# A change to a kernel

A Trainium2 kernel in Tile for eight cores. Each change is traced through the code before it is run; then its result is given, and at the end why.

## The inputs

From the reference program:

~~~python
kernel_name = 'mk_xattn_seq_d2_seqx_r4_44d6f7'
~~~

The reference program's inputs, by name, type and shape, before any split over the cores:

~~~text
x: bfloat16 [2, 512, 320]
ctx_768: bfloat16 [2, 1024, 192]
L0_xattn_Wq: bfloat16 [320, 320]
L0_xattn_Wk: bfloat16 [192, 320]
L0_xattn_Wv: bfloat16 [192, 320]
L0_xattn_Wq_ca: bfloat16 [4, 320]
L0_xattn_Wk_ca: bfloat16 [192, 320]
L0_xattn_Wv_ca: bfloat16 [192, 320]
L0_xattn_Wout: bfloat16 [320, 320]
L0_xattn_b_out: bfloat16 [320]
L1_xattn_n1_g: bfloat16 [320]
L1_xattn_n1_b: bfloat16 [320]
L1_xattn_q1: bfloat16 [320, 320]
L1_xattn_k1: bfloat16 [320, 320]
L1_xattn_v1: bfloat16 [320, 320]
L1_xattn_o1_w: bfloat16 [320, 320]
L1_xattn_o1_b: bfloat16 [320]
L1_xattn_n2_g: bfloat16 [320]
L1_xattn_n2_b: bfloat16 [320]
L1_xattn_q2: bfloat16 [320, 320]
L1_xattn_k2: bfloat16 [192, 320]
L1_xattn_v2: bfloat16 [192, 320]
L1_xattn_o2_w: bfloat16 [320, 320]
L1_xattn_o2_b: bfloat16 [320]
L1_xattn_n3_g: bfloat16 [320]
L1_xattn_n3_b: bfloat16 [320]
L1_xattn_ff_w1: bfloat16 [320, 2560]
L1_xattn_ff_b1: bfloat16 [2560]
L1_xattn_ff_w2: bfloat16 [1280, 320]
L1_xattn_ff_b2: bfloat16 [320]
~~~

## The kernel

This version passes the check below.

~~~python
import numpy as np
import ml_dtypes
from concourse import bass, mybir
from concourse.kernels.custom_comms.operand import DstId, remote_transfer
from concourse.libnrt import (
    PhysicalAddress,
    get_dma_mask_from_physical,
    logical_to_physical_core_id,
)
BF = mybir.dt.bfloat16
F32 = mybir.dt.float32
ACT = mybir.ActivationFunctionType
ALU = mybir.AluOpType
POOL = mybir.EngineType.Pool
EPS = 1e-5
CW = 51
def input_shard_spec():
    return {}
def _phys(node4):
    return [logical_to_physical_core_id(lg, node4, trn_type="TRN2") for lg in range(128)]
def _bf(a):
    return np.ascontiguousarray(np.asarray(a, np.float32).astype(ml_dtypes.bfloat16))
def _ap(base, *dims):
    return bass.AP(base.tensor, base.offset, [base.ap[0], *[list(d) for d in dims]])
def kernel(tc, ins, outs):
    nc = tc.nc
    out = outs[0]
    V, A, PE, G, SP = nc.vector, nc.scalar, nc.tensor, nc.gpsimd, nc.sync
    I = {k: v for k, v in ins.items()}
    W0 = lambda n: I["L0_xattn_" + n]
    W1 = lambda n: I["L1_xattn_" + n]
    idx = np.linspace(0, 191, 512).astype(np.int64)
    gat = np.zeros((4, CW, 128), np.float32)
    for q in range(4):
        for r in range(128):
            gat[q, idx[128 * q + r] - 47 * q, r] = 1.0
    msk = np.zeros((128, 4), np.float32)
    for p in range(128):
        msk[p, (p // 16) % 4] = 1.0
    c_gat = nc.inline_tensor(_bf(gat.reshape(4 * CW, 128)), "c_gat")
    c_id = nc.inline_tensor(_bf(np.eye(128)), "c_id")
    msk2 = np.zeros((128, 6), np.float32)
    msk2[:, 0:4] = msk
    for p in range(80):
        msk2[p, 4 + p // 40] = 1.0
    c_msk = nc.inline_tensor(_bf(msk2), "c_msk")
    pid = SP.partition_id()
    batch = pid // 4
    quad = pid % 4
    from contextlib import ExitStack
    with ExitStack() as st:
        wp = st.enter_context(tc.sbuf_pool(name="wp", bufs=1))
        kp = st.enter_context(tc.sbuf_pool(name="kp", bufs=2))
        pp = st.enter_context(tc.sbuf_pool(name="pp", bufs=4))
        psS = st.enter_context(tc.psum_pool(name="psS", bufs=2))
        psO = st.enter_context(tc.psum_pool(name="psO", bufs=2))
        psM = st.enter_context(tc.psum_pool(name="psM", bufs=2))
        def wt(name, shape, dt=BF):
            return wp.tile(shape, dt, name=name)
        xf = I["x"][:].flatten_outer_dims()
        cf = I["ctx_768"][:].flatten_outer_dims()
        ident = wt("ident", [128, 128])
        A.dma_start(out=ident[:], in_=c_id[:, :])
        apid = A.partition_id()
        aquad = apid % 4
        xb = wt("xb", [128, 4, 320])
        SP.dma_start(out=xb[:], in_=xf[bass.ds(batch * 512, 512), :].rearrange("(c p) d -> p c d", p=128))
        ctx = wt("ctx", [128, 8, 192])
        SP.dma_start(out=ctx[:], in_=cf[bass.ds(batch * 1024, 1024), :].rearrange("(p c) d -> p c d", p=128))
        cat = wt("cat", [4, CW])
        SP.dma_start(out=cat[:], in_=cf[bass.ds(batch * 1024 + 1020, 4), bass.ds(quad * 47, CW)])
        wqca = wt("wqca", [4, 320])
        A.dma_start(out=wqca[:], in_=W0("Wq_ca")[:])
        mask = wt("mask", [128, 6])
        A.dma_start(out=mask[:], in_=c_msk[:, :])
        def slc(name, src, p, k):
            t = wt(name, [p, k, 80])
            A.dma_start(out=t[:], in_=src[:, bass.ds(aquad * 80, 80)].rearrange("(c p) n -> p c n", p=p))
            return t
        wks = slc("wks", W0("Wk"), 96, 2)
        wqs = slc("wqs", W0("Wq"), 80, 4)
        wvs = slc("wvs", W0("Wv"), 96, 2)
        wkp = wt("wkp", [96, 2, 2, 64])
        wqp = wt("wqp", [80, 4, 2, 64])
        G.memset(wkp[:], 0.0)
        G.memset(wqp[:], 0.0)
        def ld192(eng, name, src, pad=0):
            t = wt(name, [96, 2, 320 + pad])
            eng.dma_start(out=t[:, :, 0:320], in_=src[:].rearrange("(c p) n -> p c n", p=96))
            return t
        def ld320(eng, name, src, n=320, pad=0):
            t = wt(name, [128, 3, n + pad])
            eng.dma_start(out=t[:, 0:2, 0:n], in_=src[0:256, :].rearrange("(c p) n -> p c n", p=128))
            eng.dma_start(out=t[0:64, 2, 0:n], in_=src[256:320, :])
            return t
        def ldrow(eng, name, src, n=320):
            t = wt(name, [1, n])
            eng.dma_start(out=t[:], in_=src[:].unsqueeze(0))
            return t
        wq = ld320(SP, "wq", W0("Wq"))
        wkca = ld192(SP, "wkca", W0("Wk_ca"))
        wvca = ld192(SP, "wvca", W0("Wv_ca"))
        wout = ld320(SP, "wout", W0("Wout"))
        gt = wt("gt", [CW, 128])
        SP.dma_start(out=gt[:], in_=c_gat[bass.ds(quad * CW, CW), :])
        b_out = ldrow(SP, "b_out", W0("b_out"))
        xr = wt("xr", [64, 2, 320])
        SP.dma_start(out=xr[:], in_=xf[bass.ds(pid * 128, 128), :].rearrange("(h p) d -> p h d", p=64))
        ctxo = wt("ctxo", [128, 2, 192])
        SP.dma_start(out=ctxo[:], in_=cf[bass.ds(batch * 1024 + quad * 256, 256), :].rearrange("(p c) d -> p c d", p=128))
        k2 = ld192(SP, "k2", W1("k2"), 64)
        v2 = ld192(SP, "v2", W1("v2"))
        lnv = wt("lnv", [6, 320])
        for i, n in enumerate(("n1_g", "n1_b", "n2_g", "n2_b", "n3_g", "n3_b")):
            SP.dma_start(out=lnv[i : i + 1, :], in_=W1(n)[:].unsqueeze(0))
        k1 = ld320(SP, "k1", W1("k1"), pad=64)
        v1 = ld320(SP, "v1", W1("v1"))
        q1 = ld320(SP, "q1", W1("q1"), pad=64)
        o1 = ld320(SP, "o1", W1("o1_w"))
        o1b = ldrow(SP, "o1b", W1("o1_b"))
        q2 = ld320(SP, "q2", W1("q2"), pad=64)
        o2 = ld320(SP, "o2", W1("o2_w"))
        o2b = ldrow(SP, "o2b", W1("o2_b"))
        w1 = ld320(SP, "w1", W1("ff_w1"), 2560)
        SP.dma_start(out=w1[64:65, 2, :], in_=W1("ff_b1")[:].unsqueeze(0))
        w2 = wt("w2", [128, 10, 320])
        SP.dma_start(out=w2[:], in_=W1("ff_w2")[:].rearrange("(c p) n -> p c n", p=128))
        fb2 = ldrow(SP, "fb2", W1("ff_b2"))
        def dup_tail(w):
            kn = w.shape[1]
            if kn == 2:
                G.tensor_copy(out=w[:, :, 320:384], in_=w[:, :, 256:320])
            else:
                G.tensor_copy(out=w[:, 0:2, 320:384], in_=w[:, 0:2, 256:320])
                G.tensor_copy(out=w[0:64, 2, 320:384], in_=w[0:64, 2, 256:320])
        ones = wt("ones", [1, 64])
        G.memset(ones[:], 1.0)
        rall = wt("rall", [128, 64], F32)
        G.memset(rall[:], 1.0)
        nhalf = wt("nhalf", [64, 1], F32)
        G.memset(nhalf[:], -0.5)
        v0a = wt("v0a", [128, 8, 2, 41])
        G.memset(v0a[:, :, :, 40:41], 1.0)
        v2o = wt("v2o", [128, 2, 10, 33])
        G.memset(v2o[:, :, :, 32:33], 1.0)
        k2o = wt("k2o", [128, 3, 256])
        xa = wt("xa", [128, 4, 8, 41])
        G.memset(xa[:, :, :, 40:41], 1.0)
        cva = wt("cva", [4, 8, 41])
        G.memset(cva[:, :, 40:41], 1.0)
        vs = [wt("vs%d" % h, [64, 10, 33]) for h in range(2)]
        ks = [wt("ks%d" % h, [128, 64, 3]) for h in range(2)]
        hT = [[wt("hT%d_%d" % (s, h), [128, 3, 64]) for h in range(2)] for s in range(3)]
        for h in range(2):
            G.memset(vs[h][:, :, 32:33], 1.0)
            G.memset(hT[2][h][64:65, 2, :], 1.0)
        ypay = [wt("ypay%d" % h, [64, 324]) for h in range(2)]
        for h in range(2):
            G.memset(ypay[h][:, 320:324], 0.0)
        kall = [wt("kall%d" % h, [128, 4, 192]) for h in range(2)]
        vall = [wt("vall%d" % h, [128, 2, 330]) for h in range(2)]
        orv = [wt("orv%d" % h, [64, 4, 80]) for h in range(2)]
        k2r = wt("k2r", [128, 4, 768])
        v2r = wt("v2r", [128, 4, 660])
        ybuf = wt("ybuf", [128, 8, 324])
        G.memset(ybuf[:], 0.0)
        cc = st.enter_context(
            tc.collective(
                replica_groups=[list(range(8))],
                shared_outs=[t[:] for t in (*kall, *vall, *orv, k2r, v2r, ybuf)],
                sems=8,
            )
        )
        same = _phys(0) == _phys(1)
        narm = 128 if same else 512
        def peers(arm, dests, per):
            ph = _phys(arm.node_id_4 & 1)
            lg = arm.logical % 128
            base = lg - lg % 8
            me = ph[lg]
            taken, res = 0, []
            for d in dests:
                pd = ph[base + d]
                free = get_dma_mask_from_physical(me, pd) & ~taken
                es = [e for e in range(16) if free >> e & 1][:per]
                assert len(es) == per
                m = sum(1 << e for e in es)
                taken |= m
                res.append((DstId(rid=arm.pa.rid, pnc=PhysicalAddress.from_phys(pd).pnc), m))
            return res
        passed = cc.remote_sem_update_broadcast(cc.sems[4]).ins
        def flat(t):
            return t.rearrange("p a b -> p (a b)") if len(t.shape) == 3 else t
        def send_group(sem, per, build, acquire):
            for arm in tc.SwitchCoreId([POOL], n=narm):
                r = arm.logical % 8
                tr = []
                lo = r - r % 4
                for d, (dst, m) in enumerate(peers(arm, range(lo, lo + 4), 4)):
                    es = [e for e in range(16) if m >> e & 1]
                    pieces = build(r % 4, d)
                    n = 4 // len(pieces)
                    for i, (src, to) in enumerate(pieces):
                        mk = sum(1 << e for e in es[n * i : n * i + n])
                        tr.append(remote_transfer(dst_ids=[dst], dma_engine_mask=mk, remote_sem=cc.sems[sem].sem,
                                                  src=src, dst=to))
                cc.remote_dma_fused(tr)
            cc.wait_inc(cc.sems[sem], 16, acquire=acquire)
        def send_kv(h):
            def build(r, d):
                hb = 64 * (r % 2)
                return [(flat(ks[h][:]), kall[h][:, r, :]), (flat(vs[h][:]), vall[h][hb : hb + 64, r // 2, :])]
            send_group(h, 2, build, [kall[h][:], vall[h][:]])
        def send_o(h):
            def build(r, d):
                return [(on0[h][64 * (d % 2) : 64 * (d % 2) + 64, d // 2, :], orv[h][:, r, :])]
            send_group(5 + h, 4, build, [orv[h][:]])
        def send_k2():
            def build(r, d):
                return [(flat(k2o[:]), k2r[:, r, :]), (v2o[:].rearrange("p c t d -> p (c t d)"), v2r[:, r, :])]
            send_group(7, 2, build, [k2r[:], v2r[:]])
        def send_y(h):
            for arm in tc.SwitchCoreId([POOL], n=narm):
                r = arm.logical % 8
                [(dst, m)] = peers(arm, [0], 8)
                cc.remote_dma_fused([
                    remote_transfer(dst_ids=[dst], dma_engine_mask=m, remote_sem=cc.sems[2 + h].sem,
                                    src=ypay[h][:], dst=ybuf[64 * h : 64 * h + 64, r, :])
                ])
                if r == 0:
                    cc.wait_inc(cc.sems[2 + h], 64, acquire=[ybuf[:]])
        def M(shape, dt=F32, name="M"):
            return psM.tile(shape, dt, name="M")
        def dup(base, n, step=160, cnt=64):
            return _ap(base, (step, 2), (1, cnt))
        def mm(o, l, r, start, stop, **kw):
            return PE.matmul(o, lhsT=l, rhs=r, start=start, stop=stop, **kw)
        nl = [0]
        def rcp(src, p):
            n = int(np.prod(src.shape[1:]))
            r = rall[0:p, nl[0] : nl[0] + n]
            nl[0] += n
            if len(src.shape) == 3:
                r = r.rearrange("p (a b) -> p a b", a=src.shape[1])
            V.reciprocal(out=r, in_=src)
            return r
        KC = ((0, 128), (1, 128), (2, 64))
        def bd(name, ps, n):
            t = wt(name, [80, 4, 2, n])
            for i in range(2):
                V.tensor_scalar(out=t[:, :, i, :], in0=ps, scalar1=mask[0:80, 4 + i : 5 + i], scalar2=None, op0=ALU.mult)
            return t
        V.tensor_copy(out=wkp[:, :, :, 0:40], in_=wks[:].rearrange("p c (h d) -> p c h d", h=2))
        V.tensor_copy(out=wqp[:, :, :, 0:40], in_=wqs[:].rearrange("p c (h d) -> p c h d", h=2))
        xbT = wt("xbT", [80, 4, 512])
        for t in range(4):
            ps = M([80, 512], BF)
            for c in range(4):
                PE.transpose(ps[:, c * 128 : (c + 1) * 128], xb[:, c, 80 * t : 80 * t + 80], ident[:])
            if t % 2 == 0:
                A.copy(out=xbT[:, t, :], in_=ps[:])
            else:
                V.tensor_copy(out=xbT[:, t, :], in_=ps[:])
        ps = M([80, 4, CW])
        for t in range(4):
            mm(ps[:, t, :], wqca[:, 80 * t : 80 * t + 80], cat[:], True, True)
        qc = bd("qc", ps[:], CW)
        G.tensor_copy(out=xa[:, :, :, 0:40], in_=xb[:].rearrange("p c (h d) -> p c h d", h=8))
        ctxT = wt("ctxT", [96, 2, 1024])
        def ctx_tr(hf):
            for k in range(2):
                ps = M([96, 512], BF)
                for c in range(4):
                    PE.transpose(ps[:, c * 128 : (c + 1) * 128], ctx[:, hf * 4 + c, 96 * k : 96 * k + 96], ident[:])
                if k == 0:
                    V.tensor_copy(out=ctxT[:, k, hf * 512 : hf * 512 + 512], in_=ps[:])
                else:
                    A.copy(out=ctxT[:, k, hf * 512 : hf * 512 + 512], in_=ps[:])
        ctx_tr(0)
        q0T = wt("q0T", [128, 512])
        ps = M([128, 512])
        for t in range(4):
            mm(ps[:], wqp[:, t].rearrange("p h d -> p (h d)"), xbT[:, t, :], t == 0, t == 3)
        V.tensor_copy(out=q0T[:], in_=ps[:])
        k0T = wt("k0T", [128, 1024])
        def k0proj(hf):
            ps = M([128, 512])
            for k in range(2):
                mm(ps[:], wkp[:, k].rearrange("p h d -> p (h d)"), ctxT[:, k, hf * 512 : hf * 512 + 512], k == 0, k == 1)
            V.tensor_copy(out=k0T[:, hf * 512 : hf * 512 + 512], in_=ps[:])
        def v0proj(hf):
            ps = M([128, 4, 80])
            for c in range(4):
                for k in range(2):
                    mm(ps[:, c, :], ctxT[:, k, (hf * 4 + c) * 128 : (hf * 4 + c + 1) * 128], wvs[:, k, :], k == 0, k == 1)
            V.tensor_copy(out=v0a[:, 4 * hf : 4 * hf + 4, :, 0:40], in_=ps[:].rearrange("p c (h d) -> p c h d", h=2))
        k0proj(0)
        S40 = 40.0**-0.5
        Oca = psO.tile([CW, 8, 41], F32, name="O")
        for g in range(2):
            S = psS.tile([128, 2, 512], F32, name="S")
            for c in range(2):
                for t in range(4):
                    mm(S[:, c, t * 2 * CW : (t + 1) * 2 * CW], xbT[:, t, (2 * g + c) * 128 : (2 * g + c + 1) * 128],
                       qc[:, t].rearrange("p i q -> p (i q)"), True, True)
            P = pp.tile([128, 2, 8 * CW], BF, name="Pc")
            A.activation(P[:], S[:, :, 0 : 8 * CW], ACT.Exp, scale=S40)
            for c in range(2):
                for hd in range(8):
                    mm(Oca[:, hd, :], P[:, c, hd * CW : (hd + 1) * CW], xa[:, 2 * g + c, hd, :],
                       g == 0 and c == 0 and hd == 0, g == 1 and c == 1, skip_group_check=True)
        def norm_ca(O, name):
            rc = rcp(O[:, :, 40], CW)
            hs = wt(name, [CW, 320])
            V.tensor_tensor(out=hs[:].rearrange("p (h d) -> p h d", h=8), in0=O[:, :, 0:40],
                            in1=rc.unsqueeze(2).to_broadcast([CW, 8, 40]), op=ALU.mult)
            return hs
        O0 = [None, None]
        on0 = [wt("on0_%d" % h, [128, 2, 80]) for h in range(2)]
        q0v = q0T[:].rearrange("p (r h q) -> p r h q", r=4, h=2)
        def l0_group(h, g):
            S = psS.tile([128, 2, 512], F32, name="S")
            for c in range(2):
                for hd in range(2):
                    mm(S[:, hd, c * 256 : (c + 1) * 256], k0T[64 * hd : 64 * hd + 40, (2 * g + c) * 128 : (2 * g + c + 1) * 128],
                       q0v[64 * hd : 64 * hd + 40, :, h, :], True, True)
            P = pp.tile([128, 2, 512], BF, name="P")
            A.activation(P[:], S[:], ACT.Exp, scale=S40)
            if O0[h] is None:
                O0[h] = psO.tile([128, 2, 2, 41], F32, name="O")
            n = 128 if g < 2 else 127
            for c in range(2):
                for b in range(2):
                    for hd in range(2):
                        mm(O0[h][:, b, hd, :], P[0:n, hd, c * 256 + b * 128 : c * 256 + b * 128 + 128], v0a[0:n, 2 * g + c, hd, :],
                           g == 0 and c == 0 and b == 0 and hd == 0, g == 3 and c == 1, skip_group_check=True)
        def l0_done(h):
            rc = rcp(O0[h][:, :, :, 40], 128)
            V.tensor_tensor(out=on0[h][:].rearrange("p b (h d) -> p b h d", h=2), in0=O0[h][:, :, :, 0:40],
                            in1=rc.unsqueeze(3).to_broadcast([128, 2, 2, 40]), op=ALU.mult)
            send_o(h)
        def tr64(src, dt=BF):
            ps = M([128, 3, 64], BF)
            for c, n in KC:
                PE.transpose(ps[0:n, c, :], src[:, c * 128 : c * 128 + n], ident[0:64, 0:64])
            OT = kp.tile([128, 3, 64], BF, name="OT")
            V.tensor_copy(out=OT[:, 0:2, :], in_=ps[:, 0:2, :])
            V.tensor_copy(out=OT[0:64, 2, :], in_=ps[0:64, 2, :])
            return OT
        def o_norm(O, npair, d, h):
            rc = rcp(O[:, :, 2 * d], 128)
            On = kp.tile([64, npair, 2, d], BF, name="On")
            for i in range(2):
                sl = slice(64 * i, 64 * i + 64)
                V.tensor_tensor(out=On[:, :, i, :], in0=O[sl, :, i * d : (i + 1) * d],
                                in1=rc[sl].unsqueeze(2).to_broadcast([64, npair, d]), op=ALU.mult)
            return tr64(On[:].rearrange("p t i d -> p (t i d)"))
        def o_proj(OT, w, brow, extra, resid, name, h):
            ps = M([64, 320])
            mm(ps[:], ones[0:1, :], brow[:], True, False)
            if extra is not None:
                mm(ps[:], extra[0], extra[1], False, False)
            for c, n in KC:
                mm(ps[:], OT[0:n, c, :], w[0:n, c, :], False, c == 2)
            x = wt("%s%d" % (name, h), [64, 320], F32)
            V.tensor_tensor(out=x[:], in0=ps[:], in1=resid, op=ALU.add)
            return x
        def lnorm(x, s, h):
            bs = kp.tile([64, 6], F32, name="bs")
            V.bn_stats(out=bs[:], in_=x[:])
            ag = kp.tile([64, 2], F32, name="ag")
            V.bn_aggr(out=ag[:], in_=bs[:])
            ve = kp.tile([64, 1], F32, name="ve")
            V.tensor_scalar(out=ve[:], in0=ag[:, 1:2], scalar1=EPS, scalar2=None, op0=ALU.add)
            rs = kp.tile([64, 1], F32, name="rs")
            G.tensor_tensor(out=rs[:], in0=ve[:], in1=nhalf[:], op=ALU.pow)
            z = kp.tile([64, 320], BF, name="z")
            V.tensor_scalar(out=z[:], in0=x[:], scalar1=ag[:, 0:1], scalar2=rs[:], op0=ALU.subtract, op1=ALU.mult)
            ps = M([128, 3, 64], BF)
            for c, n in KC:
                PE.transpose(ps[0:n, c, :], z[:, c * 128 : c * 128 + n], ident[0:64, 0:64])
            for c, n in KC:
                V.tensor_scalar(out=hT[s][h][0:n, c, :], in0=ps[0:n, c, :], scalar1=lnT[0:n, c, 2 * s : 2 * s + 1],
                                scalar2=lnT[0:n, c, 2 * s + 1 : 2 * s + 2], op0=ALU.mult, op1=ALU.add)
            return hT[s][h]
        def qkT(w, hs):
            ps = M([128, 3, 64])
            for u in range(3):
                for c, n in KC:
                    mm(ps[:, u, :], w[0:n, c, 128 * u : 128 * u + 128], hs[0:n, c, :], c == 0, c == 2)
            return ps
        def qbd(ps):
            qb = kp.tile([128, 3, 4, 64], BF, name="qb")
            for u in range(3):
                V.tensor_tensor(out=qb[:, u], in0=ps[:, u, :].unsqueeze(1).to_broadcast([128, 4, 64]),
                                in1=mask[:, 0:4].unsqueeze(2).to_broadcast([128, 4, 64]), op=ALU.mult)
            return qb
        def l1_main(O, qb, kfn, vfn, first, last):
            S = psS.tile([128, 2, 512], F32, name="S")
            for u in range(2):
                for j in range(2):
                    mm(S[:, j, u * 256 : (u + 1) * 256], kfn(64 * j, u),
                       qb[64 * j : 64 * j + 64, u].rearrange("p s q -> p (s q)"), True, True)
            P = pp.tile([128, 2, 512], BF, name="P")
            A.activation(P[:], S[:], ACT.Exp, scale=0.25)
            for j in range(2):
                for u in range(2):
                    for s in range(2):
                        o = u * 256 + s * 128
                        p = 4 * u + 2 * j + s
                        mm(O[:, p, :], P[:, j, o : o + 128], vfn(p), first and j == 0 and u == 0 and s == 0, last,
                           skip_group_check=True)
        def l1_tail(O, qb, kfns, vfns, last):
            n = len(kfns)
            w = 256 * (n // 2)
            S = psS.tile([128, 2, 512], F32, name="S")
            for c in range(n):
                b = 64 * (c % 2)
                mm(S[:, c % 2, (c // 2) * 256 : (c // 2) * 256 + 256], kfns[c](b, 2),
                   qb[b : b + 64, 2].rearrange("p s q -> p (s q)"), True, True)
            P = pp.tile([128, 2, 512], BF, name="P")
            A.activation(P[:, :, 0:w], S[:, :, 0:w], ACT.Exp, scale=0.25)
            for c in range(n):
                for s in range(2):
                    o = (c // 2) * 256 + s * 128
                    mm(O[:, 8 + s, :], P[:, c % 2, o : o + 128], vfns[c](8 + s), False, last and c == n - 1,
                       skip_group_check=True)
        v0proj(0)
        l0_group(0, 0)
        ctx_tr(1)
        k0proj(1)
        def caTr(hs, name):
            t = wt(name, [128, 3, CW])
            ps = M([128, 3, 64], BF)
            for c, n in KC:
                PE.transpose(ps[0:n, c, 0:CW], hs[:, c * 128 : c * 128 + n], ident[0:CW, 0:CW])
            V.tensor_copy(out=t[:, 0:2, :], in_=ps[:, 0:2, 0:CW])
            V.tensor_copy(out=t[0:64, 2, :], in_=ps[0:64, 2, 0:CW])
            return t
        caT = caTr(norm_ca(Oca, "cahs1"), "caT")
        l0_group(0, 1)
        v0proj(1)
        ps = M([80, 4, CW])
        for t in range(4):
            for c, n in KC:
                mm(ps[:, t, :], wq[0:n, c, 80 * t : 80 * t + 80], caT[0:n, c, :], c == 0, c == 2)
        q2c = bd("q2c", ps[:], CW)
        k2cT = wt("k2cT", [80, 4, 4])
        tok = [_ap(ctxT[:, k, 4 * 128 + 127 : 4 * 128 + 128], (128, 4)) for k in range(2)]
        ps = M([80, 4, 4])
        for t in range(4):
            for k in range(2):
                mm(ps[:, t, :], wkca[:, k, 80 * t : 80 * t + 80], tok[k], k == 0, k == 1)
        V.tensor_copy(out=k2cT[:], in_=ps[:])
        ps = M([4, 320])
        for k in range(2):
            mm(ps[:], tok[k], wvca[:, k, :], k == 0, k == 1)
        V.tensor_copy(out=cva[:, :, 0:40], in_=ps[:].rearrange("p (h d) -> p h d", h=8))
        S = psS.tile([128, 2, 512], F32, name="S")
        for t in range(4):
            mm(S[0:4, 0, t * 2 * CW : (t + 1) * 2 * CW], k2cT[:, t, :], q2c[:, t].rearrange("p i q -> p (i q)"), True, True)
        P2 = wt("P2", [4, 8 * CW])
        A.activation(P2[:], S[0:4, 0, 0 : 8 * CW], ACT.Exp, scale=S40)
        O2 = psM.tile([CW, 8, 41], F32, name="M")
        for hd in range(8):
            mm(O2[:, hd, :], P2[:, hd * CW : (hd + 1) * CW], cva[:, hd, :], hd == 0, True, skip_group_check=True)
        ca2T = caTr(norm_ca(O2, "cahs2"), "ca2T")
        ps = M([CW, 320])
        for c, n in KC:
            mm(ps[:], ca2T[0:n, c, :], wout[0:n, c, :], c == 0, c == 2)
        caW = wt("caW", [CW, 320])
        V.tensor_copy(out=caW[:], in_=ps[:])
        l0_group(0, 2)
        l0_group(0, 3)
        l0_done(0)
        dup_tail(k2)
        ctoT = wt("ctoT", [96, 2, 256])
        ps = M([96, 2, 256], BF)
        for k in range(2):
            for c in range(2):
                PE.transpose(ps[:, k, c * 128 : c * 128 + 128], ctxo[:, c, 96 * k : 96 * k + 96], ident[:])
        V.tensor_copy(out=ctoT[:], in_=ps[:])
        for us in ((0, 1), (2,)):
            ps = M([128, 2, 256])
            for i, u in enumerate(us):
                for k in range(2):
                    mm(ps[:, i, :], k2[:, k, 128 * u : 128 * u + 128], ctoT[:, k, :], k == 0, k == 1)
            V.tensor_copy(out=k2o[:, us[0] : us[-1] + 1, :], in_=ps[:, 0 : len(us), :])
        for c in range(2):
            ps = M([128, 320])
            for k in range(2):
                mm(ps[:], ctoT[:, k, c * 128 : (c + 1) * 128], v2[:, k, :], k == 0, k == 1)
            V.tensor_copy(out=v2o[:, c, :, 0:32], in_=ps[:].rearrange("p (t d) -> p t d", t=10))
        lnT = wt("lnT", [128, 3, 6], F32)
        ps = M([128, 3, 6], BF)
        for c, n in KC:
            PE.transpose(ps[0:n, c, :], lnv[:, c * 128 : c * 128 + n], ident[0:6, 0:6])
        V.tensor_copy(out=lnT[:, 0:2, :], in_=ps[:, 0:2, :])
        V.tensor_copy(out=lnT[0:64, 2, :], in_=ps[0:64, 2, :])
        for w in (k1, q1, q2):
            dup_tail(w)
        def chainA(h):
            OT = tr64(flat(orv[h][:]))
            x1 = o_proj(OT, wout, b_out, (gt[:, 64 * h : 64 * h + 64], caW[:]), xr[:, h, :], "x1", h)
            hs = lnorm(x1, 0, h)
            pk = qkT(k1, hs)
            V.tensor_copy(out=ks[h][:].rearrange("p q u -> p u q"), in_=pk[:])
            ps = M([64, 320])
            for c, n in KC:
                mm(ps[:], hs[0:n, c, :], v1[0:n, c, :], c == 0, c == 2)
            V.tensor_copy(out=vs[h][:, :, 0:32], in_=ps[:].rearrange("p (t d) -> p t d", t=10))
            send_kv(h)
            qb = qbd(qkT(q1, hs))
            return x1, qb
        X1, QB1 = [None, None], [None, None]
        for g in range(4):
            l0_group(1, g)
        l0_done(1)
        X1[0], QB1[0] = chainA(0)
        X1[1], QB1[1] = chainA(1)
        send_k2()
        O1 = [psO.tile([128, 10, 33], F32, name="O") for _ in range(2)]
        def kself(kh, c):
            def f(base, u):
                return _ap(kall[kh][base : base + 64, 2 * c, u : u + 1], (3, 128))
            return f
        def vself(kh, c):
            return lambda p: vall[kh][:, c, p * 33 : (p + 1) * 33]
        def selfpart(qh, kh, first, last):
            for c in range(2):
                l1_main(O1[qh], QB1[qh], kself(kh, c), vself(kh, c), first and c == 0, False)
            l1_tail(O1[qh], QB1[qh], [kself(kh, c) for c in range(2)], [vself(kh, c) for c in range(2)], last)
        selfpart(0, 0, True, False)
        selfpart(1, 0, True, False)
        selfpart(0, 1, False, True)
        def chainB(h):
            OT = o_norm(O1[h], 10, 16, h)
            x2 = o_proj(OT, o1, o1b, None, X1[h][:], "x2", h)
            hs = lnorm(x2, 1, h)
            return x2, qbd(qkT(q2, hs))
        X2, QB2 = [None, None], [None, None]
        X2[0], QB2[0] = chainB(0)
        selfpart(1, 1, False, True)
        X2[1], QB2[1] = chainB(1)
        def kx(c):
            def f(base, u):
                return k2r[base : base + 64, c // 2, u * 256 + (c % 2) * 128 : u * 256 + (c % 2) * 128 + 128]
            return f
        def vx(c):
            return lambda p: v2r[:, c // 2, (c % 2) * 330 + p * 33 : (c % 2) * 330 + (p + 1) * 33]
        def cross(h):
            O = psO.tile([128, 10, 33], F32, name="O")
            for g in range(2):
                for c in range(4 * g, 4 * g + 4):
                    l1_main(O, QB2[h], kx(c), vx(c), c == 0, False)
                cs = range(4 * g, 4 * g + 4)
                l1_tail(O, QB2[h], [kx(c) for c in cs], [vx(c) for c in cs], g == 1)
            return O
        def chainC(h, O):
            OT = o_norm(O, 10, 16, h)
            x3 = o_proj(OT, o2, o2b, None, X2[h][:], "x3", h)
            hs = lnorm(x3, 2, h)
            return x3, hs
        def ffproj(hs, off):
            ps = psS.tile([128, 2, 512], F32, name="S")
            f = ps[:].rearrange("p a b -> p (a b)")
            for u in range(10):
                for c, n in ((0, 128), (1, 128), (2, 65)):
                    mm(f[:, u * 64 : (u + 1) * 64], w1[0:n, c, off + u * 128 : off + (u + 1) * 128], hs[0:n, c, :], c == 0, c == 2)
            return f
        Oc = cross(0)
        x3, hs3 = chainC(0, Oc)
        X3, H3 = [x3, None], [hs3, None]
        Oc = cross(1)
        X3[1], H3[1] = chainC(1, Oc)
        for h in range(2):
            fg = ffproj(H3[h], 1280)
            ge = kp.tile([128, 640], BF, name="ge")
            A.activation(ge[:], fg[:, 0:640], ACT.Gelu)
            fa = ffproj(H3[h], 0)
            pr = kp.tile([128, 640], BF, name="pr")
            V.tensor_tensor(out=pr[:], in0=fa[:, 0:640], in1=ge[:], op=ALU.mult)
            ps = M([64, 320])
            mm(ps[:], ones[0:1, :], fb2[:], True, False)
            for u in range(10):
                mm(ps[:], pr[:, u * 64 : (u + 1) * 64], w2[:, u, :], False, u == 9)
            V.tensor_tensor(out=ypay[h][:, 0:320], in0=ps[:], in1=X3[h][:], op=ALU.add)
            send_y(h)
            SP.dma_start(out=out[:].flatten_outer_dims().rearrange("(r a p) f -> a p r f", r=8, a=2)[h],
                         in_=ybuf[64 * h : 64 * h + 64, :, 0:320])
        cc.wait_inc(cc.sems[4], passed.remote_sem_inc(), acquire=[ybuf[:]])
~~~

## The check

Each version is built for the chip and then run in the instruction-level simulator with its race detector on. The run must end, and the outputs must be finite and agree with the reference within bounds. A version can fail by a data race, a semaphore race, a deadlock, NaN or inf, wrong values, a read of memory that it has not written, or a refusal by the build. The simulator fills memory that was never written with NaN and refuses most reads of bytes that still belong to an earlier tile. Tile gives a tile its slot at its first write; tiles of one tag take their slots in the order in which the code first writes them, while other ready work may be reordered; a deadlock over slots is found when the kernel is built.

## Change 1, to the kernel above

~~~diff
--- before.py
+++ after.py
@@ -69,8 +69,9 @@
         SP.dma_start(out=ctx[:], in_=cf[bass.ds(batch * 1024, 1024), :].rearrange("(p c) d -> p c d", p=128))
         cat = wt("cat", [4, CW])
         SP.dma_start(out=cat[:], in_=cf[bass.ds(batch * 1024 + 1020, 4), bass.ds(quad * 47, CW)])
-        wqca = wt("wqca", [4, 320])
-        A.dma_start(out=wqca[:], in_=W0("Wq_ca")[:])
+        wqca = wt("wqca", [4, 8, 64])
+        V.memset(wqca[:], 0.0)
+        A.dma_start(out=wqca[:, :, 0:40], in_=W0("Wq_ca")[:].rearrange("p (h d) -> p h d", h=8))
         mask = wt("mask", [128, 6])
         A.dma_start(out=mask[:], in_=c_msk[:, :])
         def slc(name, src, p, k):
@@ -78,12 +79,15 @@
             A.dma_start(out=t[:], in_=src[:, bass.ds(aquad * 80, 80)].rearrange("(c p) n -> p c n", p=p))
             return t
         wks = slc("wks", W0("Wk"), 96, 2)
-        wqs = slc("wqs", W0("Wq"), 80, 4)
+        wqs = wt("wqs", [128, 4, 80])
+        for i in range(2):
+            A.dma_start(out=wqs[64 * i : 64 * i + 40], in_=W0("Wq")[:, bass.ds(aquad * 80, 80)].rearrange(
+                "(t i d) n -> i d t n", t=4, i=2)[i])
         wvs = slc("wvs", W0("Wv"), 96, 2)
         wkp = wt("wkp", [96, 2, 2, 64])
-        wqp = wt("wqp", [80, 4, 2, 64])
-        G.memset(wkp[:], 0.0)
-        G.memset(wqp[:], 0.0)
+        wqp = wt("wqp", [128, 4, 2, 64])
+        V.memset(wkp[:], 0.0)
+        V.memset(wqp[:], 0.0)
         def ld192(eng, name, src, pad=0):
             t = wt(name, [96, 2, 320 + pad])
             eng.dma_start(out=t[:, :, 0:320], in_=src[:].rearrange("(c p) n -> p c n", p=96))
@@ -144,8 +148,13 @@
         v2o = wt("v2o", [128, 2, 10, 33])
         G.memset(v2o[:, :, :, 32:33], 1.0)
         k2o = wt("k2o", [128, 3, 256])
-        xa = wt("xa", [128, 4, 8, 41])
-        G.memset(xa[:, :, :, 40:41], 1.0)
+        xa = wt("xa", [128, 4, 8, 64])
+        V.memset(xa[:, :, :, 41:64], 0.0)
+        V.memset(xa[:, :, :, 40:41], 1.0)
+        wqx = wt("wqx", [128, 3, 8, 64])
+        wkx = wt("wkx", [96, 2, 8, 64])
+        G.memset(wqx[:, :, :, 40:64], 0.0)
+        G.memset(wkx[:, :, :, 40:64], 0.0)
         cva = wt("cva", [4, 8, 41])
         G.memset(cva[:, :, 40:41], 1.0)
         vs = [wt("vs%d" % h, [64, 10, 33]) for h in range(2)]
@@ -235,6 +244,17 @@
             return _ap(base, (step, 2), (1, cnt))
         def mm(o, l, r, start, stop, **kw):
             return PE.matmul(o, lhsT=l, rhs=r, start=start, stop=stop, **kw)
+        zer = wt("zer", [128, 512])
+        V.memset(zer[:], 0.0)
+        bank = [None]
+        def keep(rhs, n=1, w=180):
+            for _ in range(n):
+                mm(bank[0][:, 330 : 330 + w], zer[0 : rhs.shape[0], 0:128], rhs, False, False, skip_group_check=True)
+        def newO():
+            O = psO.tile([128, 512], F32, name="O")
+            mm(O[:, :], zer[:, 0:128], zer[:], True, False, skip_group_check=True)
+            bank[0] = O
+            return O
         nl = [0]
         def rcp(src, p):
             n = int(np.prod(src.shape[1:]))
@@ -245,27 +265,27 @@
             V.reciprocal(out=r, in_=src)
             return r
         KC = ((0, 128), (1, 128), (2, 64))
-        def bd(name, ps, n):
-            t = wt(name, [80, 4, 2, n])
-            for i in range(2):
-                V.tensor_scalar(out=t[:, :, i, :], in0=ps, scalar1=mask[0:80, 4 + i : 5 + i], scalar2=None, op0=ALU.mult)
-            return t
-        V.tensor_copy(out=wkp[:, :, :, 0:40], in_=wks[:].rearrange("p c (h d) -> p c h d", h=2))
-        V.tensor_copy(out=wqp[:, :, :, 0:40], in_=wqs[:].rearrange("p c (h d) -> p c h d", h=2))
-        xbT = wt("xbT", [80, 4, 512])
+        xbT = wt("xbT", [128, 4, 512])
+        for c in range(4):
+            e = (V, G)[c % 2]
+            e.tensor_copy(out=xa[:, c, :, 0:40], in_=xb[:, c].rearrange("p (h d) -> p h d", h=8))
         for t in range(4):
-            ps = M([80, 512], BF)
+            ps = M([128, 512], BF)
             for c in range(4):
-                PE.transpose(ps[:, c * 128 : (c + 1) * 128], xb[:, c, 80 * t : 80 * t + 80], ident[:])
+                PE.transpose(ps[:, c * 128 : (c + 1) * 128], xa[:, c, 2 * t : 2 * t + 2, :].rearrange("p h d -> p (h d)"), ident[:])
             if t % 2 == 0:
                 A.copy(out=xbT[:, t, :], in_=ps[:])
             else:
                 V.tensor_copy(out=xbT[:, t, :], in_=ps[:])
-        ps = M([80, 4, CW])
+        ps = M([128, 4, CW])
         for t in range(4):
-            mm(ps[:, t, :], wqca[:, 80 * t : 80 * t + 80], cat[:], True, True)
-        qc = bd("qc", ps[:], CW)
-        G.tensor_copy(out=xa[:, :, :, 0:40], in_=xb[:].rearrange("p c (h d) -> p c h d", h=8))
+            mm(ps[:, t, :], wqca[:, 2 * t : 2 * t + 2, :].rearrange("p h d -> p (h d)"), cat[:], True, True)
+        qc = wt("qc", [128, 4, CW])
+        V.tensor_copy(out=qc[:], in_=ps[:])
+        V.tensor_copy(out=wkp[:, :, :, 0:40], in_=wks[:].rearrange("p c (h d) -> p c h d", h=2))
+        for i in range(2):
+            V.tensor_copy(out=wqp[64 * i : 64 * i + 40, :, :, 0:40],
+                          in_=wqs[64 * i : 64 * i + 40].rearrange("p c (h d) -> p c h d", h=2))
         ctxT = wt("ctxT", [96, 2, 1024])
         def ctx_tr(hf):
             for k in range(2):
@@ -296,19 +316,23 @@
             V.tensor_copy(out=v0a[:, 4 * hf : 4 * hf + 4, :, 0:40], in_=ps[:].rearrange("p c (h d) -> p c h d", h=2))
         k0proj(0)
         S40 = 40.0**-0.5
-        Oca = psO.tile([CW, 8, 41], F32, name="O")
+        Oca = newO()
+        Ocav = Oca[0:CW, 0:328].rearrange("p (h d) -> p h d", h=8)
         for g in range(2):
             S = psS.tile([128, 2, 512], F32, name="S")
             for c in range(2):
                 for t in range(4):
-                    mm(S[:, c, t * 2 * CW : (t + 1) * 2 * CW], xbT[:, t, (2 * g + c) * 128 : (2 * g + c + 1) * 128],
-                       qc[:, t].rearrange("p i q -> p (i q)"), True, True)
+                    for i in range(2):
+                        o = (c * 4 + t) * CW
+                        r = slice(64 * i, 64 * i + 64)
+                        mm(S[:, i, o : o + CW], xbT[r, t, (2 * g + c) * 128 : (2 * g + c + 1) * 128], qc[r, t, :], True, True)
             P = pp.tile([128, 2, 8 * CW], BF, name="Pc")
             A.activation(P[:], S[:, :, 0 : 8 * CW], ACT.Exp, scale=S40)
             for c in range(2):
                 for hd in range(8):
-                    mm(Oca[:, hd, :], P[:, c, hd * CW : (hd + 1) * CW], xa[:, 2 * g + c, hd, :],
-                       g == 0 and c == 0 and hd == 0, g == 1 and c == 1, skip_group_check=True)
+                    o = (c * 4 + hd // 2) * CW
+                    mm(Ocav[:, hd, :], P[:, hd % 2, o : o + CW], xa[:, 2 * g + c, hd, 0:41],
+                       False, g == 1 and c == 1, skip_group_check=True)
         def norm_ca(O, name):
             rc = rcp(O[:, :, 40], CW)
             hs = wt(name, [CW, 320])
@@ -322,18 +346,19 @@
             S = psS.tile([128, 2, 512], F32, name="S")
             for c in range(2):
                 for hd in range(2):
-                    mm(S[:, hd, c * 256 : (c + 1) * 256], k0T[64 * hd : 64 * hd + 40, (2 * g + c) * 128 : (2 * g + c + 1) * 128],
-                       q0v[64 * hd : 64 * hd + 40, :, h, :], True, True)
+                    mm(S[:, hd, c * 256 : (c + 1) * 256], k0T[64 * hd : 64 * hd + 64, (2 * g + c) * 128 : (2 * g + c + 1) * 128],
+                       q0v[64 * hd : 64 * hd + 64, :, h, :], True, True)
             P = pp.tile([128, 2, 512], BF, name="P")
             A.activation(P[:], S[:], ACT.Exp, scale=S40)
             if O0[h] is None:
-                O0[h] = psO.tile([128, 2, 2, 41], F32, name="O")
+                Oh = newO()
+                O0[h] = Oh[:, 0:164].rearrange("p (a b d) -> p a b d", a=2, b=2)
             n = 128 if g < 2 else 127
             for c in range(2):
                 for b in range(2):
                     for hd in range(2):
                         mm(O0[h][:, b, hd, :], P[0:n, hd, c * 256 + b * 128 : c * 256 + b * 128 + 128], v0a[0:n, 2 * g + c, hd, :],
-                           g == 0 and c == 0 and b == 0 and hd == 0, g == 3 and c == 1, skip_group_check=True)
+                           False, g == 3 and c == 1, skip_group_check=True)
         def l0_done(h):
             rc = rcp(O0[h][:, :, :, 40], 128)
             V.tensor_tensor(out=on0[h][:].rearrange("p b (h d) -> p b h d", h=2), in0=O0[h][:, :, :, 0:40],
@@ -408,7 +433,7 @@
                     for s in range(2):
                         o = u * 256 + s * 128
                         p = 4 * u + 2 * j + s
-                        mm(O[:, p, :], P[:, j, o : o + 128], vfn(p), first and j == 0 and u == 0 and s == 0, last,
+                        mm(O[:, p, :], P[:, j, o : o + 128], vfn(p), False, last,
                            skip_group_check=True)
         def l1_tail(O, qb, kfns, vfns, last):
             n = len(kfns)
@@ -437,20 +462,25 @@
             V.tensor_copy(out=t[:, 0:2, :], in_=ps[:, 0:2, 0:CW])
             V.tensor_copy(out=t[0:64, 2, :], in_=ps[0:64, 2, 0:CW])
             return t
-        caT = caTr(norm_ca(Oca, "cahs1"), "caT")
+        caT = caTr(norm_ca(Ocav, "cahs1"), "caT")
+        for c, n in KC:
+            G.tensor_copy(out=wqx[0:n, c, :, 0:40], in_=wq[0:n, c, :].rearrange("p (h d) -> p h d", h=8))
+        for k in range(2):
+            G.tensor_copy(out=wkx[:, k, :, 0:40], in_=wkca[:, k, :].rearrange("p (h d) -> p h d", h=8))
         l0_group(0, 1)
         v0proj(1)
-        ps = M([80, 4, CW])
+        ps = M([128, 4, CW])
         for t in range(4):
             for c, n in KC:
-                mm(ps[:, t, :], wq[0:n, c, 80 * t : 80 * t + 80], caT[0:n, c, :], c == 0, c == 2)
-        q2c = bd("q2c", ps[:], CW)
-        k2cT = wt("k2cT", [80, 4, 4])
+                mm(ps[:, t, :], wqx[0:n, c, 2 * t : 2 * t + 2, :].rearrange("p h d -> p (h d)"), caT[0:n, c, :], c == 0, c == 2)
+        q2c = wt("q2c", [128, 4, CW])
+        V.tensor_copy(out=q2c[:], in_=ps[:])
+        k2cT = wt("k2cT", [128, 4, 4])
         tok = [_ap(ctxT[:, k, 4 * 128 + 127 : 4 * 128 + 128], (128, 4)) for k in range(2)]
-        ps = M([80, 4, 4])
+        ps = M([128, 4, 4])
         for t in range(4):
             for k in range(2):
-                mm(ps[:, t, :], wkca[:, k, 80 * t : 80 * t + 80], tok[k], k == 0, k == 1)
+                mm(ps[:, t, :], wkx[:, k, 2 * t : 2 * t + 2, :].rearrange("p h d -> p (h d)"), tok[k], k == 0, k == 1)
         V.tensor_copy(out=k2cT[:], in_=ps[:])
         ps = M([4, 320])
         for k in range(2):
@@ -458,12 +488,15 @@
         V.tensor_copy(out=cva[:, :, 0:40], in_=ps[:].rearrange("p (h d) -> p h d", h=8))
         S = psS.tile([128, 2, 512], F32, name="S")
         for t in range(4):
-            mm(S[0:4, 0, t * 2 * CW : (t + 1) * 2 * CW], k2cT[:, t, :], q2c[:, t].rearrange("p i q -> p (i q)"), True, True)
-        P2 = wt("P2", [4, 8 * CW])
-        A.activation(P2[:], S[0:4, 0, 0 : 8 * CW], ACT.Exp, scale=S40)
+            for i in range(2):
+                r = slice(64 * i, 64 * i + 64)
+                mm(S[0:4, i, t * CW : (t + 1) * CW], k2cT[r, t, :], q2c[r, t, :], True, True)
+        P2 = wt("P2", [4, 2, 4 * CW])
+        A.activation(P2[:], S[0:4, :, 0 : 4 * CW], ACT.Exp, scale=S40)
         O2 = psM.tile([CW, 8, 41], F32, name="M")
         for hd in range(8):
-            mm(O2[:, hd, :], P2[:, hd * CW : (hd + 1) * CW], cva[:, hd, :], hd == 0, True, skip_group_check=True)
+            mm(O2[:, hd, :], P2[:, hd % 2, (hd // 2) * CW : (hd // 2 + 1) * CW], cva[:, hd, :], hd == 0, True,
+               skip_group_check=True)
         ca2T = caTr(norm_ca(O2, "cahs2"), "ca2T")
         ps = M([CW, 320])
         for c, n in KC:
@@ -497,8 +530,8 @@
             PE.transpose(ps[0:n, c, :], lnv[:, c * 128 : c * 128 + n], ident[0:6, 0:6])
         V.tensor_copy(out=lnT[:, 0:2, :], in_=ps[:, 0:2, :])
         V.tensor_copy(out=lnT[0:64, 2, :], in_=ps[0:64, 2, :])
-        for w in (k1, q1, q2):
-            dup_tail(w)
+        dup_tail(k1)
+        dup_tail(q1)
         def chainA(h):
             OT = tr64(flat(orv[h][:]))
             x1 = o_proj(OT, wout, b_out, (gt[:, 64 * h : 64 * h + 64], caW[:]), xr[:, h, :], "x1", h)
@@ -519,7 +552,7 @@
         X1[0], QB1[0] = chainA(0)
         X1[1], QB1[1] = chainA(1)
         send_k2()
-        O1 = [psO.tile([128, 10, 33], F32, name="O") for _ in range(2)]
+        O1 = [newO()[:, 0:330].rearrange("p (t d) -> p t d", t=10) for _ in range(2)]
         def kself(kh, c):
             def f(base, u):
                 return _ap(kall[kh][base : base + 64, 2 * c, u : u + 1], (3, 128))
@@ -538,6 +571,7 @@
             x2 = o_proj(OT, o1, o1b, None, X1[h][:], "x2", h)
             hs = lnorm(x2, 1, h)
             return x2, qbd(qkT(q2, hs))
+        dup_tail(q2)
         X2, QB2 = [None, None], [None, None]
         X2[0], QB2[0] = chainB(0)
         selfpart(1, 1, False, True)
@@ -549,7 +583,7 @@
         def vx(c):
             return lambda p: v2r[:, c // 2, (c % 2) * 330 + p * 33 : (c % 2) * 330 + (p + 1) * 33]
         def cross(h):
-            O = psO.tile([128, 10, 33], F32, name="O")
+            O = newO()[:, 0:330].rearrange("p (t d) -> p t d", t=10)
             for g in range(2):
                 for c in range(4 * g, 4 * g + 4):
                     l1_main(O, QB2[h], kx(c), vx(c), c == 0, False)
~~~

### Trace

1. Hunks in order.
   - `wqca` becomes [4,8,64], zeroed on V, with a DMA into columns 0:40.
   - `wqs` becomes [128,4,80], loaded by two DMAs at partitions 0 and 64. `wqp` gets 128 partitions. The `wkp` and `wqp` memsets move to V.
   - `xa` widens to 64 columns per head. `wqx` and `wkx` are new, with columns 40:64 zeroed on G.
   - `zer`, `keep` and `newO` are added.
   - `bd` goes. `xbT` and `qc` become 128 partitions.
   - Cross-attention scores use two 64-row halves, `S[:, i, ...]`.
   - `l0_group` contracts 64 rows. `O0`, `O1` and `cross` use `newO` views, and `start` becomes False.
   - `q2c`, `k2cT` and `P2` are re-laid.
   - `dup_tail(q2)` moves below `chainB`'s definition.

2. `wqca`: `V.memset(wqca[:], 0.0)` precedes the DMA into `wqca[:, :, 0:40]`. The overlap is a write after write that Tile orders. The source view is [4,8,40] and the destination is [4,8,40]. All 64 columns of each head are therefore defined, 40:64 being zero.

3. `wqs`: the source `"(t i d) n -> i d t n"` with t=4, i=2 gives d=40, since 4·2·40 = 320. `[i]` leaves [40,4,80], equal to `wqs[64*i : 64*i + 40]`. Rows 40..63 and 104..127 are never written. Are they read? The only reader is `in_=wqs[64 * i : 64 * i + 40]`, so they are not. The target `wqp` was zeroed over 128 partitions, so its gap rows are zero. Partition starts are 0 and 64 for both input and output.

4. `xa` holds 1.0 in column 40 and zeros in 41:64, and the copies fill 0:40 for c = 0, 2 on V and c = 1, 3 on G. The transpose takes `xa[:, c, 2 * t : 2 * t + 2, :]`, 128 columns, so rows 40 and 104 of `xbT` become 1.0. Does that one leak into scores? For `q0T` it meets `wqp` rows 40 and 104, which are zero. For the CA scores it meets `qc` rows 40 and 104, made from `wqca` columns 40 of each head, also zero. Both products are 0·1, finite. `xbT` row 64i+d of block t is feature 80t+40i+d, and `wqp` row 64i+d of block t is the same feature.

5. CA scores, g=0. At c=0, t=0: i=0 writes `S[:, 0, 0:51]` and i=1 writes `S[:, 1, 0:51]`. At c=1, t=3 the offset is 7·51 = 357, ending at 408. The exp reads 0:408 of both, all written. The lookup for head hd is `P[:, hd % 2, o : o + CW]` with `o = (c * 4 + hd // 2) * CW`; hd=5, c=1 gives half 1, offset 6·51, which is t=2, i=1. That matches. The two halves are different row tiles, and the Trainium skill's PSUM page warns that two row tiles may not write one bank together. Here [128,2,512] fp32 spans two banks, and i picks the bank, so each row tile has its own.

6. `newO` takes [128,512] fp32, exactly one 2 KiB bank. PSUM stays at 2·2 + 2 + 2 = 8 banks. Its matmul `zer[:, 0:128]` by `zer[:]` with start True writes 0 to all 128×512 words and sets their bits. Later matmuls use start False and so add onto zero. The skill's PSUM page says a matmul without `first_mm` adds where the bit is set. Does any later start True hit that bank while it is live? Users of an O bank are `Ocav`, `O0`, `O1` and `cross`, and each now passes False, `l1_tail` included. `zer` is memset over all 128×512 before any call. `keep` is never called.

7. Slots of tag O, two buffers. Oca takes a, `O0[0]` b. `O0[1]` needs a: `norm_ca(Ocav)` reads Oca before `l0_group(1, 0)`. Then O1's two zero matmuls are written together, needing b (freed by `l0_done(0)`) and a (freed by `l0_done(1)`). Both releases come earlier in the code and depend on nothing after. `cross(0)` needs O1[0]'s slot, read in `chainB(0)`; `cross(1)` needs O1[1]'s, read in `chainB(1)`. No cycle forms.

8. Views: `Oca[0:CW, 0:328]` is 8·41 = 328; `Oh[:, 0:164]` is 2·2·41 = 164; 0:330 is 10·33. Readers index `[:, :, 40]`, `[:, :, :, 40]` and `[:, :, 2 * d]`, which these views carry. `rall` columns still total 8+4+8+4+40 = 64.

9. `l0_group` reads rows 64hd..64hd+64 of `k0T` and `q0T`. Rows 40..63 come from zero columns of `wkp` and `wqp`; both tiles are written over all 128 partitions. The two hd halves again go to separate banks, `S[:, hd, ...]`.

10. `wqx`: columns 40:64 are zeroed for 128 partitions, and 0:40 is copied for `0:n`. For c=2, rows 64:128 of 0:40 stay unwritten, and the matmul reads `wqx[0:n, c, ...]` with n=64, never touching them. `wkx` is fully written for k=0,1. G reads only SBUF here.

11. The second attention: `S[0:4, i, t*CW : ...]` runs to 204 in each half, and the exp reads `S[0:4, :, 0 : 4 * CW]`. `P2[:, hd % 2, (hd // 2) * CW ...]` picks i, t correctly. `q2c` and `k2cT` rows 40..63 are zero.

12. `dup_tail(q2)` stands after `send_k2()` but before the call `chainB(0)`, which is the first `qkT(q2, hs)`. Could G stall in a way that closes a loop? G's earlier waits are for arrivals from `send_o`, `send_kv` and `send_k2`, and none of those payloads uses q2. `lnorm`'s `pow` on G is in the same position already.

13. Names: `bd` has no caller left. `mask` columns 4:6 are merely unused. Space grows by about 7 KiB, and the listed tiles come to roughly 155 KiB of about 208 KiB, so space is not close.

14. Weighing: no fault was found. The riskiest new access is the all-ones row 40 of `xbT` entering 64-row and 128-row contractions. It is closed by the zeros of `V.memset(wqca[:], 0.0)` and `V.memset(wqp[:], 0.0)`. The accumulation onto `newO`'s zeros is second, closed by its whole-bank start True. The forecast is a pass.

Verdict before the run: it passes the check (chance of passing: 88 in 100).

### Result

The version passed the check.

## Why change 1 passed

A near version read memory that it had not written, or went out of bounds:

~~~text
concourse.bass_interp.WorkerFailure: Worker process crashed during simulation: 1 (exit code 1), 2 (exit code 1), 3 (exit code 1), 4 (exit code 1), 5 (exit code 1), 6 (exit code 1), 7 (exit code 1), 8 (exit code 1)
Worker 1 raised RuntimeError: Attempt to read data for sbuf tensor wqx_213 (id: 46) accessed memory that's partially uninitialized
(The other workers' errors are in this exception's `raised`, and on stderr.)
~~~

From that version to this one:

~~~diff
--- before.py
+++ after.py
@@ -154,4 +154,6 @@
         wqx = wt("wqx", [128, 3, 8, 64])
         wkx = wt("wkx", [96, 2, 8, 64])
+        G.memset(wqx[:, :, :, 40:64], 0.0)
+        G.memset(wkx[:, :, :, 40:64], 0.0)
         cva = wt("cva", [4, 8, 41])
         G.memset(cva[:, :, 40:41], 1.0)
~~~

The place most easily broken is the gap in the padded weights. The copies into `wqx` fill only `[0:n, c, :, 0:40]` and those into `wkx` only `[:, k, :, 0:40]`. The projections, however, take `wqx[0:n, c, 2 * t : 2 * t + 2, :]` and the matching `wkx` slice: 128 columns, of which 48 (40:64 of both heads) are filled only by the memsets.

`G.memset(wqx[:, :, :, 40:64], 0.0)` and its `wkx` twin write them. The near version differs by exactly these two lines, and its message says a read of `wqx_213` met memory "that's partially uninitialized". The reader is likely the `q2c` projection matmul, since the message names no instruction. An unwritten gap in `wkx` would likely be refused in the same way (not run).

With the memsets, rows 40..63 and 104..127 of `q2c` and `k2cT` are zero and add nothing to the 64-row score sums. The part of `wqx` that stays unwritten, rows 64:128 of `c == 2` in columns 0:40, lies outside `n = 64`.

The rule is the check's, and the message shows it: every byte that such a matmul reads must have been written. The old kernel had no such gap, because it read `wq` and `wkca` directly.

On a chip. No chip run of this version is shown, and a pass in the simulator leaves that open.

The trace in hindsight. The forecast was right. Step 10 decided it: it saw "columns 40:64 are zeroed", which is the point where the near version failed, and that the `c == 2` read stops at n=64. Step 11 builds on it for `q2c` and `k2cT`. Step 14 ranked the ones in row 40 of `xbT` as riskiest; that risk is real and also closed.

Step 12 is false in "G's earlier waits are for arrivals": `cc.wait_inc` by default only declares the count and holds no engine, and later accesses to the `acquire` buffers wait. The moved `dup_tail(q2)` touches none of them, so its conclusion stands.

The pass settles, for the simulator, the zeroed gaps, the O slots and the accumulation onto `newO`'s zeros.

To carry over. When weights are re-laid with padding between heads, compare the columns each copy fills with the columns the matmul slices, and find the write that covers the difference before the first read.
